# Start-up schedule: filler matmuls on the tensor engine before the attention loop, and unit 1's down projection spread further into the first trip

A Trainium2 kernel in raw Bass, reviewed for correctness before it was run.

## The reference

~~~python
import numpy as np
import jax
import jax.numpy as jnp
def _softmax(x, axis=-1):
    return jax.nn.softmax(x, axis=axis)
def _gelu(x):
    return jax.nn.gelu(x, approximate=True)
def _silu(x):
    return jax.nn.silu(x)
def _sigmoid(x):
    return jax.nn.sigmoid(x)
def _layernorm(x, axis=-1, eps=1e-05):
    m = jnp.mean(x, axis=axis, keepdims=True)
    v = jnp.var(x, axis=axis, keepdims=True)
    return (x - m) / jnp.sqrt(v + eps)
def _scatter_add(tgt, idx, src, axis=0):
    return tgt.at[idx].add(src)
def _segment_sum(src, seg, n):
    return jax.ops.segment_sum(src, seg, n)
kernel_name = 'mk_recurrent_d1_jaxref_r8_2fecbe'
def setup_inputs(seed: int=0):
    np.random.seed(seed)
    _w = jnp.asarray
    def _L0_attn_setup():
        import jax, jax.numpy as jnp
        import numpy as np
        D = 128
        H = 16
        HD = D // H
        EPS = 1e-06
        def rms_norm(x, w):
            xf = x.astype(jnp.float32)
            rms = jnp.sqrt(jnp.mean(xf * xf, axis=-1, keepdims=True) + EPS)
            return (xf / rms * w.astype(jnp.float32)).astype(x.dtype)
        key = jax.random.key(seed)
        ks = jax.random.split(key, 6)
        B, S = (2, 256)
        x = jax.random.normal(ks[0], (B, S, D), dtype=jnp.float32)
        Wqkv = jax.random.normal(ks[1], (3 * D, D), dtype=jnp.float32) * (1.0 / np.sqrt(D))
        bqkv = jax.random.normal(ks[2], (3 * D,), dtype=jnp.float32) * 0.02
        Wproj = jax.random.normal(ks[3], (D, D), dtype=jnp.float32) * (1.0 / np.sqrt(D))
        bproj = jax.random.normal(ks[4], (D,), dtype=jnp.float32) * 0.02
        qn_w = jnp.ones((HD,), dtype=jnp.float32)
        kn_w = jnp.ones((HD,), dtype=jnp.float32)
        return {'x': x, 'Wqkv': Wqkv, 'bqkv': bqkv, 'Wproj': Wproj, 'bproj': bproj, 'qn_w': qn_w, 'kn_w': kn_w}
    _L0_attn_in = _L0_attn_setup()
    def _L0_ffn_setup():
        import jax, jax.numpy as jnp
        import numpy as np
        DIM = 128
        HIDDEN = 384
        SCALE = 1.0 / 127.0
        def _dequant(w_int, dtype):
            return w_int.astype(dtype) * jnp.asarray(SCALE, dtype)
        key = jax.random.key(seed)
        k_x, k_g, k_u, k_d = jax.random.split(key, 4)
        x = jax.random.normal(k_x, (4, 256, DIM), dtype=jnp.float32)
        w_gate = jax.random.randint(k_g, (HIDDEN, DIM), -127, 128, dtype=jnp.int32)
        w_up = jax.random.randint(k_u, (HIDDEN, DIM), -127, 128, dtype=jnp.int32)
        w_down = jax.random.randint(k_d, (DIM, HIDDEN), -127, 128, dtype=jnp.int32)
        return {'x': x, 'w_gate': w_gate, 'w_up': w_up, 'w_down': w_down}
    _L0_ffn_in = _L0_ffn_setup()
    _d = {'L0_attn_x': _L0_attn_in['x'], 'L0_attn_Wqkv': _L0_attn_in['Wqkv'], 'L0_attn_bqkv': _L0_attn_in['bqkv'], 'L0_attn_Wproj': _L0_attn_in['Wproj'], 'L0_attn_bproj': _L0_attn_in['bproj'], 'L0_attn_qn_w': _L0_attn_in['qn_w'], 'L0_attn_kn_w': _L0_attn_in['kn_w'], 'L0_ffn_w_gate': _L0_ffn_in['w_gate'], 'L0_ffn_w_up': _L0_ffn_in['w_up'], 'L0_ffn_w_down': _L0_ffn_in['w_down']}
    _x0 = _d['L0_attn_x']
    _d['L0_attn_x'] = jax.random.normal(jax.random.fold_in(jax.random.key(seed), 1), (4, 1024, 128), dtype=_x0.dtype)
    del _x0
    return _d
def reference(L0_attn_x, L0_attn_Wqkv, L0_attn_bqkv, L0_attn_Wproj, L0_attn_bproj, L0_attn_qn_w, L0_attn_kn_w, L0_ffn_w_gate, L0_ffn_w_up, L0_ffn_w_down):
    def _L0_attn_ref(x, Wqkv, bqkv, Wproj, bproj, qn_w, kn_w):
        import jax, jax.numpy as jnp
        import numpy as np
        D = 128
        H = 16
        HD = D // H
        EPS = 1e-06
        def rms_norm(x, w):
            xf = x.astype(jnp.float32)
            rms = jnp.sqrt(jnp.mean(xf * xf, axis=-1, keepdims=True) + EPS)
            return (xf / rms * w.astype(jnp.float32)).astype(x.dtype)
        B, S, _ = x.shape
        qkv = x @ Wqkv.T + bqkv
        qkv = qkv.reshape(B, S, 3, H, HD)
        q, k, v = (qkv[:, :, 0], qkv[:, :, 1], qkv[:, :, 2])
        q = rms_norm(q, qn_w)
        k = rms_norm(k, kn_w)
        q = q.transpose(0, 2, 1, 3)
        k = k.transpose(0, 2, 1, 3)
        v = v.transpose(0, 2, 1, 3)
        scale = 1.0 / np.sqrt(HD)
        scores = jnp.einsum('bhsd,bhtd->bhst', q, k) * scale
        attn = jax.nn.softmax(scores, axis=-1)
        out = jnp.einsum('bhst,bhtd->bhsd', attn, v)
        out = out.transpose(0, 2, 1, 3).reshape(B, S, D)
        return out @ Wproj.T + bproj
    def _L0_ffn_ref(x, w_gate, w_up, w_down):
        import jax, jax.numpy as jnp
        import numpy as np
        DIM = 128
        HIDDEN = 384
        SCALE = 1.0 / 127.0
        def _dequant(w_int, dtype):
            return w_int.astype(dtype) * jnp.asarray(SCALE, dtype)
        wg = _dequant(w_gate, x.dtype)
        wu = _dequant(w_up, x.dtype)
        wd = _dequant(w_down, x.dtype)
        gate = jnp.einsum('bsd,hd->bsh', x, wg)
        up = jnp.einsum('bsd,hd->bsh', x, wu)
        h = jax.nn.silu(gate) * up
        return jnp.einsum('bsh,dh->bsd', h, wd)
    x = L0_attn_x
    xn = _layernorm(x, axis=-1)
    s = _L0_attn_ref(xn, L0_attn_Wqkv, L0_attn_bqkv, L0_attn_Wproj, L0_attn_bproj, L0_attn_qn_w, L0_attn_kn_w)
    g = _silu(_L0_ffn_ref(xn, L0_ffn_w_gate, L0_ffn_w_up, L0_ffn_w_down))
    x = x + s * g
    return x
_drawn_inputs = setup_inputs
def setup_inputs(seed=0):
    import zlib
    import numpy as np
    out = dict(_drawn_inputs(seed))
    spreads = {'L0_attn_qn_w': (1.0, 0.2), 'L0_attn_kn_w': (1.0, 0.2)}
    factors = {}
    for name, (base, spread) in spreads.items():
        noise = np.random.default_rng([zlib.crc32(name.encode()), seed]).standard_normal(out[name].shape)
        drawn = base * np.exp(spread * noise) if base else spread * noise
        out[name] = jnp.asarray(drawn.astype(out[name].dtype))
    for name, factor in factors.items():
        out[name] = (out[name] * factor).astype(out[name].dtype)
    return out
~~~

## The kernel before

This version passed the check below.

Parts that the change does not touch are left out, as marked.

~~~python
from contextlib import ExitStack
import concourse.bass as bass
from concourse import mybir
F32 = mybir.dt.float32
BF16 = mybir.dt.bfloat16
I32 = mybir.dt.int32
U32 = mybir.dt.uint32
ALU = mybir.AluOpType
ACT = mybir.ActivationFunctionType
AX_X = mybir.AxisListType.X
AX_XY = mybir.AxisListType.XY
P = 128
D = 128
H = 16
HD = D // H
HIDDEN = 384
HC = HIDDEN // P
B, S = 4, 1024
UNIT = 512
T = UNIT // P
UNITS = B * S // UNIT
QUADS = H // 4
KT = S // P
STEPS = QUADS * KT
GROUPS = 2 * STEPS
PARTS = 3
ROWS = PARTS * PARTS * HD
KROWS = ROWS + PARTS
SRING = 3
PRING = 8
VW = 32
BLOCKS = UNIT // VW
LN_EPS = 1e-5
RMS_EPS = 1e-6
W_SCALE = 1.0 / 127.0
SCORE_SCALE = HD ** -0.5
SAFE_BOUND = 60.0
RSQRT_MAGIC = 1597463007.0
POST_JOBS = [(2, "proj", 0)]
PREP_JOBS = [(7, "qkv", 0), (8, "qkv", 1), (9, "qkv", 2), (10, "qkv", 3)]
FFN_JOBS = [(4, "gate", 0), (5, "gate", 1), (6, "gate", 2), (12, "up", 0), (14, "up", 1), (16, "up", 2),
            (26, "down", 0)]
DOWN_STEPS = {20: 0, 22: 1, 24: 2, 26: 3}
X_T_STEP, K_T_STEP, K_SPLIT_STEP, Q_T_STEP, Q_SPLIT_STEP = 1, 17, 19, 21, 25
GENERAL_JOBS = [(0, "xT", 0)] + [(1 + t, "qkv", t) for t in range(T)] + [(5, "kT", 1), (6, "qT", 0)]
FIRST_JOBS = [(0, "xT", 0)] + [(1 + t, "qkv", t) for t in range(T)] + [(5, "qT", 0), (6, "kT", 1), (7, "down", 0), (8, "down", 1)]
SECOND_JOBS = GENERAL_JOBS
TANH_GATE_GROUP = 16
TANH_Y_GROUP = 60
LATE_TANH_GROUP = 8
LATE_G2_STEP = 6
X_STATS_STEPS = (26, 28, 29)
RMS_STEPS = {11: (0, 1), 12: (2,), 13: (3, 4)}
class Jobs:
    def __init__(self, jobs, before):
        self.order = [(name, arg) for _, name, arg in sorted(jobs)]
        self.steps = [step for step, _, _ in sorted(jobs)]
        self.before = before
    def free(self, name, arg=0):
        return self.before + self.order.index((name, arg))
    def filled(self, name, arg=0):
        return self.before + self.order.index((name, arg)) + 1
    def at(self, step):
        return [job for job, s in zip(self.order, self.steps) if s == step]
def jobs_of(post, prep, before):
    return Jobs(POST_JOBS * post + (PREP_JOBS + FFN_JOBS) * prep, before)
N_GENERAL, N_POST, N_FIRST = len(GENERAL_JOBS), len(POST_JOBS), len(FIRST_JOBS)
N_NEXT = len(PREP_JOBS) + len(FFN_JOBS)
LAST_JOBS = Jobs(POST_JOBS, N_FIRST + (UNITS - 2) * N_NEXT + (UNITS - 1) * N_POST)
def slot_of(g):
    return 1 if g == GROUPS - 1 else g % SRING
def last_user(g):
    slot = slot_of(g)
    return next(k for k in range(g - 1, g - 6, -1) if slot_of(k % GROUPS) == slot)
def attention_ffn(nc, x, WqkvT, bqkv, WprojT, bproj, qn_w, kn_w, w_gateT, w_upT, w_downT, out, force_general=False):
    with ExitStack() as ctx:
        def sb(name, shape, dt=F32):
            return ctx.enter_context(nc.sbuf_tensor(name, shape, dt))
        def sem(name):
            return ctx.enter_context(nc.semaphore(name))
        q_rows = nc.dram_tensor("q_rows", (UNITS, H, HD, PARTS, UNIT), BF16, kind="Internal").ap()
        k_rows = nc.dram_tensor("k_rows", (B, PARTS, HD, H, S), BF16, kind="Internal").ap()
        shifts = nc.dram_tensor("shifts", (UNITS, PARTS, H, UNIT), BF16, kind="Internal").ap()
        scores = ctx.enter_context(nc.psum_tensor("scores", [P, SRING, 2, 512], F32))
        heads_o = ctx.enter_context(nc.psum_tensor("heads_o", [P, UNIT], F32))
        misc = ctx.enter_context(nc.psum_tensor("misc", [P, 512], F32))
        x_all = sb("x_all", [P, UNITS * T, D])
        g2_all = sb("g2_all", [P, UNITS * T, D])
        v_all = sb("v_all", [P, UNITS * T, D])
        k_ring = sb("k_ring", [KROWS, QUADS, 4, S], BF16)
        q_ring = sb("q_ring", [KROWS, QUADS, 4, UNIT], BF16)
        v_ring = sb("v_ring", [P, QUADS, KT, 4, VW])
        probs = sb("probs", [P, PRING, 2, UNIT])
        ident = sb("ident", [P, P])
        wqkv = sb("wqkv", [P, 3 * D])
        bqkv_b = sb("bqkv_b", [P, 3 * D])
        wproj = sb("wproj", [P, D])
        bproj_b = sb("bproj_b", [P, D])
        norm_w = sb("norm_w", [P, 2])
        norm_rows = sb("norm_rows", [1, 2, HD])
        bound = sb("bound", [1, HD + 2])
        unsafe = sb("unsafe", [1, 1], I32)
        w_ffn = sb("w_ffn", [P, 3, HIDDEN])
        early = probs[:].rearrange("p a b c -> p (a b c)")
        w_int = early[:, 0:3 * HIDDEN].bitcast(I32).rearrange("p (w h) -> p w h", w=3)
        zero_words = UNITS * PARTS * H * UNIT // P // 2
        zeros = early[:, 3 * HIDDEN:3 * HIDDEN + zero_words]
# ... lines 108 to 128 left out
        class Workspace:
            def __init__(self, tag, room, bank, n, parts=None):
                self.bank = bank
                self.xn = room(tag + "xn", [P, T, D])
                self.xT = room(tag + "xT", [P, UNIT])
                self.qk = room(tag + "qk", [P, T, 2 * D])
                self.sq = room(tag + "sq", [P, T, 2 * D])
# ... lines 136 to 155 left out
        class Sems:
            def __init__(self, tag, early=0):
                self.early = early
                self.filled = sem(tag + "filled")
                self.free = sem(tag + "free")
                self.xn_ready = sem(tag + "xn_ready")
                self.sq_ready = sem(tag + "sq_ready")
# ... lines 163 to 169 left out
        def tile(name, shape, dt=F32):
            return sb(name, shape, dt)[:]
        misc_ap = misc[:]
        first_ws = Workspace("a_", tile, misc_ap, 0)
        second_ws = Workspace("b_", early_room, scores[:, 0, 0, :], 1, second_parts)
        assert early_at[0] <= PRING * 2 * UNIT
# ... lines 176 to 181 left out
        ffn_filled = sem("ffn_filled")
        ffn_free = sem("ffn_free")
        xT_ready = sem("xT_ready")
        full_ready = sem("full_ready")
# ... lines 186 to 217 left out
        K_STORED = PARTS * 16
        Q_STORED = 16
        W_DMAS = 4
        FFN_DMAS = 5
        HEAD_DMAS = 2 * PARTS
        KQ_DMAS = 2 * PARTS + 1
        ENGINES = 5
# ... lines 225 to 230 left out
        def run_bodies(engine, body):
            before = N_FIRST
            body(0, jobs_of(0, 1, before), post=False, prep=True, first=True)
            before += N_NEXT
            step = N_NEXT + N_POST
            with engine.Fori(0, UNITS - 3) as k:
                body(k + 1, jobs_of(1, 1, k * step + before), post=True, prep=True, first=False)
            before += (UNITS - 3) * step
            with engine.Fori(0, 2) as k:
                body(k + UNITS - 2, jobs_of(1, 0, k * N_POST + before), post=True, prep=False, first=False)
        first_jobs, second_jobs = Jobs(FIRST_JOBS, 0), Jobs(SECOND_JOBS, 0)
        def general_path(engine, run):
            engine.wait_ge(bound_ready, 1)
# ... lines 244 to 248 left out
        def _(sp):
# ... lines 250 to 290 left out
            def run_general():
# ... lines 292 to 299 left out
                with sp.Fori(0, UNITS) as u:
                    with sp.Fori(0, H) as h:
# ... lines 302 to 306 left out
                        for a in range(PARTS):
                            sp.dma_start(dst[:, a, :], shift_parts[:, a, :], allow_slow_non_contiguous=True
                                         ).then_inc(g_stored, 16)
                sp.wait_ge(g_stored, (UNITS * H + 1) * PARTS * 16)
# ... lines 311 to 331 left out
            load_k(0, slice(0, 4), 0, 4, kq_loaded[0])
            load_quads(0, range(1, QUADS), first=True)
            store_q(1, 0, second_ws, second)
            def body(i, jobs, post, prep, first):
# ... lines 336 to 352 left out
        def _(pool):
            nc.gpsimd.memset(ident[:], 0.0).then_inc(ident_zero, 1)
            pool.wait_ge(ident_zero, 1)
            nc.gpsimd.affine_select(out=ident[:], in_=ident[:], compare_op=ALU.not_equal, fill=1.0, base=0,
                                    pattern=[[-1, P]], channel_multiplier=1).then_inc(ident_ready, 1)
            pool.wait_ge(ident_ready, 1)
# ... lines 359 to 365 left out
            def square(jobs, ws, s):
                pool.wait_ge(s.free, jobs.filled("qkv", T - 1) + s.early)
                nc.gpsimd.tensor_tensor(ws.sq, ws.qk, ws.qk, ALU.mult).then_inc(s.sq_ready, 1)
            def norm(m, p, ws, s):
# ... lines 370 to 402 left out
            pool.wait_ge(ones_set, 1)
            pool.wait_ge(main.free, first_jobs.filled("qkv", T - 1))
            pool.wait_ge(second.free, second_jobs.filled("qkv", T - 1))
            load_v(0, first=True)
            norm(0, 0, first_ws, main)
            norm(1, 0, second_ws, second)
# ... lines 409 to 419 left out
            run_bodies(pool, body)
        @block.tensor
        def _(pe):
            def transposed(bank, tiles):
                for t, tile in enumerate(tiles):
                    last = nc.tensor.transpose(bank[:, t * P:(t + 1) * P], tile, ident[:])
                return last
            def prep_job(name, arg, p, jobs, ws, s):
                halves = [job for job, _ in jobs.order if job in ("kT", "qT")]
                need(pe, s.free, jobs.free(name, arg) + s.early)
                if name == "xT":
                    pe.wait_ge(s.xn_ready, p + 1)
                    last = transposed(ws.bank, [ws.xn[:, t, :] for t in range(T)])
                elif name == "qkv":
                    last = nc.tensor.matmul(ws.bank[:, 0:3 * D], ws.xT[:, arg * P:(arg + 1) * P], wqkv[:],
                                            start=True, stop=True)
                else:
                    pe.wait_ge(s.qkn_ready, 2 * p + 1 + halves.index(name))
                    last = transposed(ws.bank, [ws.qkn[:, t, arg * D:(arg + 1) * D] for t in range(T)])
                last.then_inc(s.filled, 1)
            def ffn_job(name, arg, i, jobs):
                need(pe, main.free, jobs.free(name, arg))
                if (name, arg) == ("gate", 0):
                    pe.wait_ge(xT_ready, i + 1)
                w = w_ffn[:, 0 if name == "gate" else 1, arg * P:(arg + 1) * P]
                nc.tensor.matmul(misc_ap, w, first_ws.xT, start=True, stop=True).then_inc(main.filled, 1)
            def down(tiles, jobs, arg=0):
                if tiles[0] == 0:
                    pe.wait_ge(main.free, jobs.free("down", arg))
                for t in tiles:
                    for c in range(HC):
                        last = nc.tensor.matmul(misc[:, t * D:(t + 1) * D], gate[:, c, t * P:(t + 1) * P],
                                                w_ffn[:, 2, c * D:(c + 1) * D], start=c == 0, stop=c == HC - 1)
                if tiles[-1] == T - 1:
                    last.then_inc(main.filled, 1)
            def project(i, jobs):
                need(pe, main.free, jobs.free("proj"))
                pe.wait_ge(attn_ready, i)
                for t in range(T):
                    last = nc.tensor.matmul(misc[:, t * D:(t + 1) * D], attnT[:, t * P:(t + 1) * P], wproj[:],
                                            start=True, stop=True)
                last.then_inc(main.filled, 1)
            pe.wait_ge(ident_ready, 1)
            pe.wait_ge(w_loaded, W_DMAS * 16)
            def run_general():
                with pe.Fori(0, UNITS) as u:
                    jobs = Jobs(GENERAL_JOBS, u * N_GENERAL)
                    for name, arg in jobs.order:
                        prep_job(name, arg, u, jobs, first_ws, general)
                with pe.Fori(0, UNITS * H) as n:
                    pe.wait_ge(g_loaded, (n + 1) * (HEAD_DMAS * 16))
                    for t in range(T):
                        if t < 2:
                            pe.wait_ge(g_shift, n + 1)
                        else:
                            pe.wait_ge(g_max, n * T + t - 1)
                        for half in range(2):
                            last = nc.tensor.matmul(scores[:, t % 2, half, :], q_ring[0:ROWS, 0, 0, t * P:(t + 1) * P],
                                                    k_ring[0:ROWS, 0, 0, half * 512:(half + 1) * 512],
                                                    start=True, stop=True)
                        last.then_inc(g_scores, 1)
                pe.drain().then_inc(g_over, 1)
            general_path(pe, run_general)
            def first_job(name, arg):
                prep_job(name, arg, 0, first_jobs, first_ws, main)
            def second_job(name, arg):
                prep_job(name, arg, 0, second_jobs, second_ws, second)
            def early_hidden(unit, which, banks):
                for c in range(HC):
                    last = nc.tensor.matmul(banks[c], w_ffn[:, which, c * P:(c + 1) * P],
                                            (first_ws, second_ws)[unit].xT, start=True, stop=True)
                last.then_inc(ffn_filled, 1)
            gates = [gate_banks[:, c, :] for c in range(HC)]
            first_job("xT", 0)
            second_job("xT", 0)
            for t in range(T):
                first_job("qkv", t)
                second_job("qkv", t)
            pe.wait_ge(w_ready, 1)
            early_hidden(0, 0, gates)
            early_hidden(0, 1, up_banks)
            first_job("qT", 0)
            second_job("kT", 1)
            first_job("kT", 1)
            pe.wait_ge(ffn_free, 1)
            early_hidden(1, 0, gates)
            second_job("qT", 0)
            pe.wait_ge(ffn_free, 2)
            down(range(T), first_jobs)
            early_hidden(1, 1, up_banks)
            pe.wait_ge(ffn_free, 4)
            down([0, 1], first_jobs, 1)
            def score_group(g, i, first):
                q, t, pair = g // (2 * KT), g // 2 % KT, g % 2
                if first and g == 0:
                    pe.wait_ge(second.free, N_GENERAL)
                if g % (2 * KT) == 0:
                    pe.wait_ge(kq_loaded[q], (i + 1) * (KQ_DMAS * 16))
                if not first or last_user(g) >= 0:
                    pe.wait_ge(probs_ready, i * GROUPS + last_user(g) + 1)
                for k in range(2):
                    j = 2 * pair + k
                    last = nc.tensor.matmul(scores[:, slot_of(g), k, :], k_ring[:, q, j, t * P:(t + 1) * P],
                                            q_ring[:, q, j, :], start=True, stop=True)
                last.then_inc(scores_ready, 1)
            def weigh_v(n, i):
                q, t = n // KT, n % KT
                if t == 0:
                    pe.wait_ge(v_loaded[q], i + 1)
                    need(pe, o_free, i * QUADS + q)
                pe.wait_ge(probs_ready, i * GROUPS + 2 * n + 2)
                for j in range(4):
                    last = nc.tensor.matmul(heads_o[j * VW:(j + 1) * VW, :], v_ring[:, q, t, j, :],
                                            probs[:, (2 * n + j // 2) % PRING, j % 2, :],
                                            start=t == 0, stop=t == KT - 1)
                last.then_inc(probs_used, 1)
            def body(i, jobs, post, prep, first):
                score_group(0, i, first)
                for n in range(STEPS):
                    score_group(2 * n + 1, i, first)
                    if not prep and n < STEPS - 1:
                        score_group(2 * n + 2, i, first)
                    if n > 0:
                        weigh_v(n - 1, i)
                    elif post:
                        weigh_v(STEPS - 1, i - 1)
                    if prep and n < STEPS - 1:
                        score_group(2 * n + 2, i, first)
                    for name, arg in jobs.at(n):
                        if (n, name, arg) in PREP_JOBS:
                            prep_job(name, arg, i + 1, jobs, first_ws, main)
                        elif name == "proj":
                            project(i, jobs)
                        elif name != "down":
                            ffn_job(name, arg, i, jobs)
                    if prep and n in DOWN_STEPS:
                        down([DOWN_STEPS[n]], jobs)
                    if first and n < 2:
                        down([2 + n], first_jobs, 1)
            run_bodies(pe, body)
            weigh_v(STEPS - 1, UNITS - 1)
            project(UNITS, LAST_JOBS)
        @block.scalar
        def _(act):
            act.dma_start(norm_rows[0:1, 0, :], qn_w[0:1, 0:HD]).then_inc(norm_loaded, 16)
            act.dma_start(norm_rows[0:1, 1, :], kn_w[0:1, 0:HD]).then_inc(norm_loaded, 16)
            act.dma_start(wqkv[:], WqkvT).then_inc(w_loaded, 16)
            act.dma_start(bqkv_b[:], bqkv.partition_broadcast(P)).then_inc(w_loaded, 16)
            act.dma_start(norm_w[:, 0:1], qn_w.rearrange("a p -> p a")).then_inc(w_loaded, 16)
            act.dma_start(norm_w[:, 1:2], kn_w.rearrange("a p -> p a")).then_inc(w_loaded, 16)
            act.dma_start(w_int[:, 0, :], w_gateT).then_inc(ffn_loaded, 16)
            act.dma_start(w_int[:, 1, :], w_upT).then_inc(ffn_loaded, 16)
            act.dma_start(w_int[:, 2, :], w_downT).then_inc(ffn_loaded, 16)
            act.dma_start(wproj[:], WprojT).then_inc(ffn_loaded, 16)
            act.dma_start(bproj_b[:], bproj.partition_broadcast(P)).then_inc(ffn_loaded, 16)
            def run_general():
                act.drain().then_inc(g_over, 1)
            general_path(act, run_general)
            def square(jobs, ws, s):
                act.wait_ge(s.free, jobs.filled("qkv", T - 1))
                nc.scalar.activation(ws.sq, ws.qk, ACT.Square).then_inc(s.sq_ready, 1)
            def early_gate_tanh(unit):
                act.wait_ge(ffn_filled, 2 * unit + 1)
                need(act, ffn_free, 2 * unit)
                nc.scalar.activation(tanh_gate[:], gate_banks, ACT.Tanh, scale=0.5).then_inc(gate_tanh_done, 1)
            def gate_tanh(jobs):
                act.wait_ge(main.free, jobs.filled("gate", HC - 1))
                nc.scalar.activation(tanh_gate[:], gate[:], ACT.Tanh, scale=0.5).then_inc(gate_tanh_done, 1)
            def y_tanh(jobs, arg=0):
                act.wait_ge(main.free, jobs.filled("down", arg))
                nc.scalar.activation(tanh_y[:], y[:], ACT.Tanh, scale=0.5).then_inc(y_tanh_done, 1)
            def first_part(n, m, ws):
                act.wait_ge(full_ready, n + 1)
                nc.scalar.activation(ws.parts[:, m, 0, :], ws.full, ACT.Copy).then_inc(part_ready, 1)
            square(first_jobs, first_ws, main)
            square(second_jobs, second_ws, second)
            early_gate_tanh(0)
            for n, (m, ws) in enumerate(((0, first_ws), (1, second_ws), (1, first_ws), (0, second_ws))):
                if n == 3:
                    early_gate_tanh(1)
                first_part(n, m, ws)
            y_tanh(first_jobs)
            act.wait_ge(second.q_split, 1)
            def body(i, jobs, post, prep, first):
                for g in range(GROUPS):
                    if g == TANH_GATE_GROUP and prep:
                        gate_tanh(jobs)
                    if g == LATE_TANH_GROUP and first:
                        y_tanh(first_jobs, 1)
                    if g == TANH_Y_GROUP and prep:
                        y_tanh(jobs)
                    act.wait_ge(scores_ready, i * GROUPS + g + 1)
                    if not first or g >= PRING:
                        act.wait_ge(probs_used, i * STEPS + (g - PRING) // 2 + 1)
                    nc.scalar.activation(probs[:, g % PRING, :, :], scores[:, slot_of(g), :, :], ACT.Exp,
# ... lines 615 to 617 left out
        def _(dve):
# ... lines 619 to 675 left out
            def transposed_x():
                transposed(first_ws.xT, first_ws.xn)
                dve.drain().then_inc(xT_ready, 1)
            def transposed_qk(m, p):
# ... lines 680 to 691 left out
            def weighted(m, ws):
                return nc.vector.tensor_scalar(ws.full, ws.bank, norm_w[:, m:m + 1], None, ALU.mult)
            def other_parts(m, ws, early_k=False):
                nc.vector.tensor_tensor(ws.rest, ws.full, ws.parts[:, m, 0, :], ALU.subtract)
# ... lines 696 to 700 left out
                return nc.vector.tensor_tensor(ws.parts[:, m, 2, :], ws.rest, ws.parts[:, m, 1, :], ALU.subtract)
            def split(m, ws, free, done):
                weighted(m, ws).then_inc(free, 1)
                dve.drain()
                nc.vector.tensor_copy(ws.parts[:, m, 0, :], ws.full)
                dve.drain()
                other_parts(m, ws).then_inc(done, 1)
            def prep_job(name, arg, u, p, jobs, ws, s):
                dve.wait_ge(s.filled, jobs.filled(name, arg))
                if name == "xT":
                    nc.vector.tensor_copy(ws.xT, ws.bank).then_inc(s.free, 1)
                elif name == "qkv":
                    nc.vector.tensor_tensor(ws.qk[:, arg, :], ws.bank[:, 0:2 * D], bqkv_b[:, 0:2 * D], ALU.add)
                    nc.vector.tensor_tensor(v_all[:, bass.ds(u * T + arg, 1), :],
                                            ws.bank[:, 2 * D:3 * D].unsqueeze(1),
                                            bqkv_b[:, 2 * D:3 * D].unsqueeze(1), ALU.add).then_inc(s.free, 1)
                elif name == "kT":
                    need(dve, s.k_stored, (p + s.early) * K_STORED)
                    split(arg, ws, s.free, s.k_split)
                else:
                    need(dve, s.q_stored, (p + s.early) * Q_STORED)
                    split(arg, ws, s.free, s.q_split)
            def ffn_job(name, arg, u, jobs):
                dve.wait_ge(main.filled, jobs.filled(name, arg))
                if name == "gate":
                    nc.vector.tensor_copy(gate[:, arg, :], misc_ap).then_inc(main.free, 1)
                elif name == "up":
                    dve.wait_ge(gate_tanh_done, u + 1)
                    nc.vector.scalar_tensor_tensor(tanh_gate[:, arg, :], tanh_gate[:, arg, :], 1.0, gate[:, arg, :],
                                                   ALU.add, ALU.mult)
                    dve.drain()
                    nc.vector.scalar_tensor_tensor(gate[:, arg, :], tanh_gate[:, arg, :], 0.5, misc_ap,
                                                   ALU.mult, ALU.mult).then_inc(main.free, 1)
                else:
                    nc.vector.tensor_copy(y[:], misc_ap).then_inc(main.free, 1)
            def early_gates(unit):
                dve.wait_ge(gate_tanh_done, unit + 1)
                nc.vector.scalar_tensor_tensor(tanh_gate[:], tanh_gate[:], 1.0, gate_banks, ALU.add, ALU.mult
                                               ).then_inc(ffn_free, 1)
                dve.drain()
            def early_ups(unit):
                dve.wait_ge(ffn_filled, 2 * unit + 2)
                for c in range(HC):
                    last = nc.vector.scalar_tensor_tensor(gate[:, c, :], tanh_gate[:, c, :], 0.5, up_banks[c],
                                                          ALU.mult, ALU.mult)
                last.then_inc(ffn_free, 1)
            def gate_of_y(u):
                dve.wait_ge(y_tanh_done, u + 1)
# ... lines 749 to 763 left out
            def join(i, jobs):
# ... lines 765 to 767 left out
                nc.vector.tensor_tensor(joined_t, misc[:].rearrange("p (t c) -> p t c", t=T),
                                        bproj_b[:].unsqueeze(1).broadcast_to([P, T, D]), ALU.add
                                        ).then_inc(main.free, 1)
                dve.drain()
                nc.vector.scalar_tensor_tensor(joined_t, joined_t, 0.5, g2_all[:, tiles, :], ALU.mult, ALU.mult)
# ... lines 773 to 779 left out
            nc.vector.tensor_reduce(bound[0:1, HD:HD + 1], bound[0:1, 0:HD], AX_X, ALU.max,
                                    apply_absolute_value=True)
            dve.drain()
            nc.vector.tensor_scalar(bound[0:1, HD + 1:HD + 2], bound[0:1, HD:HD + 1],
# ... lines 784 to 790 left out
            def run_general():
                dve.wait_ge(w_loaded, W_DMAS * 16)
                nc.vector.engine_nop().then_inc(general.free, 1)
                nc.vector.engine_nop().then_inc(g_shift, 1)
                dve.wait_ge(x_rest, (UNITS - 2) * 16)
# ... lines 796 to 810 left out
                    dve.drain()
                    dve.wait_ge(g_stored, (n + 1) * (PARTS * 16))
                    nc.vector.tensor_scalar(shift_parts[:, 0, :], row_max[:], -1.0, None, ALU.mult)
                    dve.drain()
                    nc.vector.scalar_tensor_tensor(shift_rest[:], row_max[:], -1.0, shift_parts[:, 0, :],
                                                   ALU.mult, ALU.subtract)
                    dve.drain()
                    nc.vector.tensor_copy(shift_parts[:, 1, :], shift_rest[:])
                    dve.drain()
                    nc.vector.tensor_tensor(shift_parts[:, 2, :], shift_rest[:], shift_parts[:, 1, :],
                                            ALU.subtract).then_inc(g_shift, 1)
                dve.drain().then_inc(g_over, 1)
            general_path(dve, run_general)
            def first_job(name, arg):
                prep_job(name, arg, 0, 0, first_jobs, first_ws, main)
            def second_job(name, arg):
                prep_job(name, arg, 1, 0, second_jobs, second_ws, second)
            def early_weighted(name, m, jobs, ws, s):
                dve.wait_ge(s.filled, jobs.filled(name, m))
                weighted(m, ws).then_inc(s.free, 1)
                dve.drain().then_inc(full_ready, 1)
            def early_parts(n, m, ws, done):
                dve.wait_ge(part_ready, n + 1)
                other_parts(m, ws, early_k=m == 1).then_inc(done, 1)
                dve.drain()
            norm_x(0, first_ws, main)
            norm_x(1, second_ws, second)
            dve.wait_ge(w_loaded, W_DMAS * 16)
            first_job("xT", 0)
            second_job("xT", 0)
            for t in range(T):
                first_job("qkv", t)
                second_job("qkv", t)
            sum_squares(0, first_ws, main)
            sum_squares(0, second_ws, second)
            nc.vector.tensor_scalar(rs_x[:], rs_t[:], 1.0 / HD, RMS_EPS, ALU.mult, ALU.add)
            dve.drain()
            rsqrt(rs_x[:], rs_y[:], rs_t[:])
            nc.vector.engine_nop().then_inc(main.rms_ready, 1)
            nc.vector.engine_nop().then_inc(second.rms_ready, 1)
            early_gates(0)
            early_weighted("qT", 0, first_jobs, first_ws, main)
            early_weighted("kT", 1, second_jobs, second_ws, second)
            early_parts(0, 0, first_ws, main.q_split)
            early_weighted("kT", 1, first_jobs, first_ws, main)
            early_ups(0)
            early_parts(2, 1, first_ws, main.k_split)
            early_gates(1)
            dve.wait_ge(second.k_split, 1)
            early_weighted("qT", 0, second_jobs, second_ws, second)
            ffn_job("down", 0, 0, first_jobs)
            early_ups(1)
            gate_of_y(0)
            dve.wait_ge(x_rest, (UNITS - 2) * 16)
            x_sums(range(2 * T, 3 * T))
            x_rsqrt(range(2 * T, 3 * T))
            ffn_job("down", 1, 1, first_jobs)
            def body(i, jobs, post, prep, first):
                for n in range(STEPS):
                    if n == 0 and post:
                        take_heads(QUADS - 1, i - 1)
                    if n == 0 and prep:
                        norm_x(i + 2, first_ws, main)
                        dve.drain()
                    if n and n % KT == 0:
                        if n == KT and first:
                            dve.wait_ge(second.k_stored, K_STORED)
                            dve.wait_ge(second.q_stored, Q_STORED)
                        take_heads(n // KT - 1, i)
                    for name, arg in jobs.at(n):
                        if (n, name, arg) in PREP_JOBS:
                            prep_job(name, arg, i + 2, i + 1, jobs, first_ws, main)
                        elif name == "proj":
                            join(i, jobs)
                        else:
                            ffn_job(name, arg, i + 2, jobs)
                    if prep and n == X_T_STEP:
                        transposed_x()
                    elif prep and n == K_T_STEP:
                        transposed_qk(1, i + 1)
                    elif prep and n == K_SPLIT_STEP:
                        split_transposed(1, main.k_stored, (i + 1) * K_STORED, main.k_split)
                    elif prep and n == Q_T_STEP:
                        transposed_qk(0, i + 1)
                    elif prep and n == Q_SPLIT_STEP:
                        split_transposed(0, main.q_stored, (i + 1) * Q_STORED, main.q_split)
                    if n in RMS_STEPS and prep:
                        for piece in RMS_STEPS[n]:
                            rms(piece, i + 1, main)
                    if first and n == LATE_G2_STEP:
                        gate_of_y(1)
                    if first and n in X_STATS_STEPS:
                        half = (UNITS - 3) * T // 2
                        if n == X_STATS_STEPS[0]:
                            x_sums(range(3 * T, 3 * T + half))
                        elif n == X_STATS_STEPS[1]:
                            x_sums(range(3 * T + half, UNITS * T))
                        else:
                            x_rsqrt(range(3 * T, UNITS * T))
                if prep:
                    gate_of_y(i + 2)
            run_bodies(dve, body)
            take_heads(QUADS - 1, UNITS - 1)
            join(UNITS, LAST_JOBS)
def kernel(**inputs):
    import numpy as np
    import concourse.bacc as bacc
    from concourse.bass_utils import run_bass_kernel_spmd
    w_down = inputs["L0_ffn_w_down"]
    laid_out = {
        "x": inputs["L0_attn_x"],
        "WqkvT": inputs["L0_attn_Wqkv"].T,
        "bqkv": inputs["L0_attn_bqkv"],
        "WprojT": np.asarray(inputs["L0_attn_Wproj"]).T.reshape(QUADS, 4, HD, D).transpose(1, 0, 2, 3).reshape(D, D),
        "bproj": inputs["L0_attn_bproj"],
        "qn_w": np.tile(np.asarray(inputs["L0_attn_qn_w"]), H)[None, :],
        "kn_w": np.tile(np.asarray(inputs["L0_attn_kn_w"]), H)[None, :],
        "w_gateT": inputs["L0_ffn_w_gate"].T,
        "w_upT": inputs["L0_ffn_w_up"].T,
        "w_downT": np.asarray(w_down).reshape(D, HC, P).transpose(2, 1, 0).reshape(P, HC * D),
    }
    nc = bacc.Bacc("TRN2", target_bir_lowering=False, num_devices=1)
    arrays, args = {}, []
    for name, a in laid_out.items():
        a = np.ascontiguousarray(a)
        arrays[f"in_{name}"] = a
        args.append(nc.dram_tensor(f"in_{name}", a.shape, mybir.dt.from_np(a.dtype), kind="ExternalInput").ap())
    out = nc.dram_tensor("out_0", (B, S, D), F32, kind="ExternalOutput").ap()
    attention_ffn(nc, *args, out)
    r = run_bass_kernel_spmd(nc, [arrays], core_ids=[0])
    return r.results[0]["out_0"]
~~~

## The change

The change keeps the PE array busy through the waits of the start-up phase, so that its clock does not fall back before the score matmuls begin. Seven throwaway matmuls of `ident` against `first_ws.xT` go into PSUM banks whose contents have already been consumed. Unit 1's down projection now leaves only tile 0 before the loop and issues tiles 1 to 3 in steps 0 to 2 of the first body. The vector engine's copy of that result moves to step 2 (`LATE_Y_STEP`), so the vector engine can enter the body without waiting for it.

~~~diff
--- before.py
+++ after.py
@@ -47,8 +47,9 @@
 SECOND_JOBS = GENERAL_JOBS
 TANH_GATE_GROUP = 16
 TANH_Y_GROUP = 60
 LATE_TANH_GROUP = 8
+LATE_Y_STEP = 2
 LATE_G2_STEP = 6
 X_STATS_STEPS = (26, 28, 29)
 RMS_STEPS = {11: (0, 1), 12: (2,), 13: (3, 4)}
 class Jobs:
@@ -488,8 +489,11 @@
                 for c in range(HC):
                     last = nc.tensor.matmul(banks[c], w_ffn[:, which, c * P:(c + 1) * P],
                                             (first_ws, second_ws)[unit].xT, start=True, stop=True)
                 last.then_inc(ffn_filled, 1)
+            def keep_warm(n, bank):
+                for _ in range(n):
+                    nc.tensor.matmul(bank, ident[:], first_ws.xT, start=True, stop=True)
             gates = [gate_banks[:, c, :] for c in range(HC)]
             first_job("xT", 0)
             second_job("xT", 0)
             for t in range(T):
@@ -497,8 +501,10 @@
                 second_job("qkv", t)
             pe.wait_ge(w_ready, 1)
             early_hidden(0, 0, gates)
             early_hidden(0, 1, up_banks)
+            pe.wait_ge(main.free, first_jobs.free("qT"))
+            keep_warm(5, misc_ap)
             first_job("qT", 0)
             second_job("kT", 1)
             first_job("kT", 1)
             pe.wait_ge(ffn_free, 1)
@@ -506,10 +512,12 @@
             second_job("qT", 0)
             pe.wait_ge(ffn_free, 2)
             down(range(T), first_jobs)
             early_hidden(1, 1, up_banks)
+            pe.wait_ge(ffn_free, 3)
+            keep_warm(2, gates[0])
             pe.wait_ge(ffn_free, 4)
-            down([0, 1], first_jobs, 1)
+            down([0], first_jobs, 1)
             def score_group(g, i, first):
                 q, t, pair = g // (2 * KT), g // 2 % KT, g % 2
                 if first and g == 0:
                     pe.wait_ge(second.free, N_GENERAL)
@@ -553,10 +561,10 @@
                         elif name != "down":
                             ffn_job(name, arg, i, jobs)
                     if prep and n in DOWN_STEPS:
                         down([DOWN_STEPS[n]], jobs)
-                    if first and n < 2:
-                        down([2 + n], first_jobs, 1)
+                    if first and n < 3:
+                        down([1 + n], first_jobs, 1)
             run_bodies(pe, body)
             weigh_v(STEPS - 1, UNITS - 1)
             project(UNITS, LAST_JOBS)
         @block.scalar
@@ -863,9 +871,8 @@
             gate_of_y(0)
             dve.wait_ge(x_rest, (UNITS - 2) * 16)
             x_sums(range(2 * T, 3 * T))
             x_rsqrt(range(2 * T, 3 * T))
-            ffn_job("down", 1, 1, first_jobs)
             def body(i, jobs, post, prep, first):
                 for n in range(STEPS):
                     if n == 0 and post:
                         take_heads(QUADS - 1, i - 1)
@@ -896,8 +903,10 @@
                         split_transposed(0, main.q_stored, (i + 1) * Q_STORED, main.q_split)
                     if n in RMS_STEPS and prep:
                         for piece in RMS_STEPS[n]:
                             rms(piece, i + 1, main)
+                    if first and n == LATE_Y_STEP:
+                        ffn_job("down", 1, 1, first_jobs)
                     if first and n == LATE_G2_STEP:
                         gate_of_y(1)
                     if first and n in X_STATS_STEPS:
                         half = (UNITS - 3) * T // 2
~~~

## The check

The check is the build for the chip, then a run in the instruction-level simulator with its race detector on. The run must end, and the outputs must be finite and agree with the reference within bounds. The ways it can end:

A. it passes
B. a data race: two accesses to the same memory (SBUF, PSUM or DRAM) that nothing orders, a PSUM bank conflict among them
C. a semaphore race: a wait that different increments can meet, or an increment or clear that is not ordered with a wait and can change what the wait sees
D. deadlock or hang: instructions wait on each other for ever, whether the build finds the cycle, the simulator stops, or the run times out
E. NaN or inf turns up in an output or on the way
F. wrong values: finite, but they differ from the reference by more than the check allows
G. a read of memory that was never written or still holds another tile's data, or an access out of bounds
H. the build refuses the kernel: no space, an operand or instruction that the hardware rules do not allow, or a check of the builder such as low-precision accumulation
I. the chip stops the program with an error

## The review, before the run

**Semaphore counts.** `FIRST_JOBS` gives `free("qT")` = 5, `free("down", 1)` = 8 and `filled("down", 1)` = 9. The new `pe.wait_ge(main.free, first_jobs.free("qT"))` waits for 5, meaning xT plus four qkv jobs. `keep_warm` increments nothing, so no count shifts. Tile 3 in step 2 still gives the ninth `main.filled`, and the moved `ffn_job("down", 1, 1, first_jobs)` still gives the ninth `main.free`.

**Deadlock.** ACT stops at group 8 in `y_tanh(first_jobs, 1)` until `main.free` is 9. DVE supplies that at step 2, after PE finishes its step 2. PE needs at most `probs_ready` 4 by then, for `score_group(6)` and `weigh_v(1)`, and ACT has produced up to 8. The gate job at PE step 4 needs `main.free` 9 and `xT_ready` 1. PE's other waits there reach only `probs_ready` 8. No cycle.

**misc bank.** The five fillers start after DVE's read of qkv 3. The qT transposes overwrite them in PE order. Tiles 0 to 3 of the late down write disjoint columns, and no other job uses misc before step 4. Safe.

**gates[0].** `ffn_free` reaches 3 when `early_gates(1)` finishes, and that waited for the ACT tanh of the same banks. `early_ups(1)` reads `up_banks`, which are other banks. Score groups overwrite later on the same engine. Safe.

**gate, y, tanh_y.** `gate` is next written at DVE step 4, after the wait for `main.filled` 9. `y` is rewritten at step 2, after `gate_of_y(0)` has waited for `y_tanh_done`. `tanh_y` is rewritten only after `main.free` 9. Safe.

**first_ws.xT.** This deserves the least trust. Every filler reads it as the moving operand.
- The first five are covered: `first_job("qT", 0)` follows them on PE, and DVE waits for its `main.filled` (6) in `early_weighted`.
- The last two, `keep_warm(2, gates[0])`, run after `early_hidden(1, 1, up_banks)`, which made the last `ffn_filled` increment (4).

DVE rewrites the buffer in body 0 at step 1: `transposed(first_ws.xT, first_ws.xn)`. Its waits on PE before that point are:
- `main.filled` 8 in `ffn_job("down", 0, 0, ...)`, sent before those fillers;
- `ffn_filled` 4 in `early_ups(1)`, also sent before them;
- `second.filled` for qT, earlier still.

`gate_of_y(0)` waits on an ACT result that needs only `main.free` 8. `x_rest` counts input loads. The first `take_heads` comes at step 8. `norm_x(2, ...)` is partly hidden, but it consumes x and its statistics and has no evident reason to wait for PE.

PE's first increment after the fillers is `scores_ready` from group 0. Nothing visible on DVE depends on it before step 1. The waits `pe.wait_ge(ffn_free, 3)` and `(ffn_free, 4)` order DVE before PE, the wrong direction.

The old code had no such late read. It also had DVE wait for `main.filled` 9 before entering the body, and that increment would have come after the fillers. Moving the wait to step 2 puts it one step after the overwrite. So PE's read and DVE's write of `first_ws.xT` have no semaphore path between them. The Trainium skill's architecture overview says the engines run in parallel and synchronize only through semaphores.

In time the fillers probably end well before the transpose, since DVE first does `early_ups(1)`, the y gate, the x sums and a norm. The filler results are also discarded, so values should stay right. A detector based on ordering should still report the pair. The remaining doubt is a wait in the omitted helpers, or a detector that looks only at actual overlap.

**Shapes and numerics.** The fillers multiply a 128×128 fp32 `ident` by a 128×512 operand into one bank, with `start=True, stop=True`. This is legal, and nothing consumes the product.

A 17%, B 77%, C 1%, D 2%, E 0.5%, F 1%, G 0.5%, H 0.5%, I 0.5%.

Forecast: B.

## The result

The version failed with a data race.

~~~text
RaceCondition: Single-core race (core 0)
WRITE(a_xT) without proper synchronization with prior op READ(a_xT) which is PE instruction #63, but this WRITE is only synchronized with PE instructions through #61.
Prior Instruction I-1135 :  PE Matmult out=[dt.float32@scores_set+512:[[3072, 128], [1, 512]]] in=[dt.float32@a_xT_set:[[512, 128], [1, 512]], dt.float32@ident_set:[[128, 128], [1, 128]]] start_tensor_calc=True stop_tensor_calc=True tile_size=(128, 128) tile_position=(0, 0) 
Current Instruction I-4218 : DVE StreamTranspose out=[dt.float32@a_xT_set:[[512, 32], [128, 4], [1, 32]]] in=[dt.float32@a_xn_set:[[512, 32], [128, 4], [1, 32]]] 
~~~

## The repair

A later version passed the same check. Against the failing version:

~~~diff
--- before.py
+++ after.py
@@ -486,30 +486,30 @@
             def second_job(name, arg):
                 prep_job(name, arg, 0, second_jobs, second_ws, second)
             def early_hidden(unit, which, banks):
                 for c in range(HC):
                     last = nc.tensor.matmul(banks[c], w_ffn[:, which, c * P:(c + 1) * P],
                                             (first_ws, second_ws)[unit].xT, start=True, stop=True)
                 last.then_inc(ffn_filled, 1)
             def keep_warm(n, bank):
                 for _ in range(n):
-                    nc.tensor.matmul(bank, ident[:], first_ws.xT, start=True, stop=True)
+                    nc.tensor.matmul(bank[:, 0:3 * D], ident[:], wqkv[:], start=True, stop=True)
             gates = [gate_banks[:, c, :] for c in range(HC)]
             first_job("xT", 0)
             second_job("xT", 0)
             for t in range(T):
                 first_job("qkv", t)
                 second_job("qkv", t)
             pe.wait_ge(w_ready, 1)
             early_hidden(0, 0, gates)
             early_hidden(0, 1, up_banks)
             pe.wait_ge(main.free, first_jobs.free("qT"))
-            keep_warm(5, misc_ap)
+            keep_warm(7, misc_ap)
             first_job("qT", 0)
             second_job("kT", 1)
             first_job("kT", 1)
             pe.wait_ge(ffn_free, 1)
             early_hidden(1, 0, gates)
             second_job("qT", 0)
             pe.wait_ge(ffn_free, 2)
             down(range(T), first_jobs)
             early_hidden(1, 1, up_banks)
~~~

## Which parts matter

Each of these was run through the same check:

- only the part of the repair at lines 495 to 495 (from `nc.tensor.matmul(bank, ident[:], first_ws.xT, start=True, stop=True)`) of the failing version: passed the check
- only the part of the repair at lines 506 to 506 (from `keep_warm(5, misc_ap)`) of the failing version: failed with a data race, as before

## Why

**The fault.** `keep_warm` issues `nc.tensor.matmul(bank, ident[:], first_ws.xT, start=True, stop=True)` with no increment. The tool names `first_ws.xT` as `a_xT`. The second batch, `keep_warm(2, gates[0])`, is the last PE work that reads it before the loop. Nothing tells the vector engine, before its write at step 1, that this read has finished.

**Counting the PE instructions.** Count transposes and matmuls only, starting at 1:
- two xT jobs: 1 to 8
- eight qkv jobs: 9 to 16
- `early_hidden(0, 0, gates)` and `early_hidden(0, 1, up_banks)`: 17 to 22
- `keep_warm(5, misc_ap)`: 23 to 27
- qT, kT, kT (four transposes each): 28 to 39
- `early_hidden(1, 0, gates)`: 40 to 42
- second qT: 43 to 46
- `down(range(T), first_jobs)`, 4 × 3 matmuls: 47 to 58
- `early_hidden(1, 1, up_banks)`: 59 to 61
- `keep_warm(2, gates[0])`: 62 and 63

By this count, #61 carries the fourth `ffn_filled` increment and #63 is the second of the two late fillers. The operands agree: the read takes `a_xT` and `ident`, and the output lies in `scores` rather than `misc`.

**The vector engine's side.** The last PE increment it waits for before body 0 is `ffn_filled` 4, in `early_ups(1)`. That covers PE through #61, as the message says. At step 1 (`X_T_STEP`) of that body, `transposed(first_ws.xT, first_ws.xn)` writes the buffer; this is the reported DVE StreamTranspose. The PE waits `ffn_free` 3 and 4 order DVE before PE, so they do not help.

The removed line `ffn_job("down", 1, 1, first_jobs)` before the body used to wait for `main.filled` 9. That wait would have covered the fillers, because the increment comes later on PE. The change moves it to `LATE_Y_STEP` = 2, one step after the overwrite. The fault is therefore a new late reader combined with a postponed wait.

The first five fillers read the same buffer but are ordered: `first_job("qT", 0)` follows them on PE, and DVE waits for its `main.filled`.

**The repair.** The cure is the changed matmul, which now reads `wqkv[:]` into `bank[:, 0:3 * D]`. Alone, this line passed the check. It removes the read of `first_ws.xT`, so the step-1 write has no late filler to wait for. The visible code loads `wqkv` by one DMA, which PE awaits through `w_loaded`, and never writes it again. The narrower output slice matches the 384 columns of `wqkv`. This removes the hazard itself; the report is not merely hidden.

Changing 5 to 7 in `keep_warm(5, misc_ap)` has nothing to do with the race: alone, it failed as before. Its likely purpose is to keep the filler time similar, since 7 × 384 = 2688 columns against 5 × 512 = 2560.

**Not settled.** The message speaks of missing order; it does not show that the two accesses overlapped in time. No run shows whether moving the late copy's wait back before the body, while keeping the old operand, would also pass (not run). Part of the DVE code is left out, but the message itself rules out a later wait hidden there.

## On a chip

By the code, no wrong result should follow on a chip: the late fillers' product is never consumed, score groups overwrite that bank with `start=True`, and a reader cannot damage the DVE write, whose consumers wait for `xT_ready`. The missing order is real all the same, because the Trainium skill's architecture overview says engines synchronize only through semaphores. No chip run is shown.

## The review in hindsight

The review was right about the letter, the buffer and the pair of accesses. The deciding step was to list every wait of the vector engine on PE before `transposed(first_ws.xT, first_ws.xn)` and place each against the fillers: "`ffn_filled` 4 in `early_ups(1)`, also sent before them". That is the "through #61" of the message.

It also separated the covered batch of five from the uncovered batch of two, and saw that moving the `main.filled` 9 wait to step 2 took away the order that would have saved the code. Its judgement that values should stay right agrees with the code.

It left room for a detector that looks only at overlap in time. The message is worded in terms of synchronization, which removes that doubt for this case. There is no real flaw. Counting the PE instructions would have given 61 and 63 in advance, but the forecast did not need them.

## What to carry to other kernels

An instruction whose result is thrown away still reads its operands, so list the next writer of each operand and find an increment that cannot fire before that read has completed and on which the writer waits before it writes. When a wait is moved later in a schedule, check every buffer its engine writes between the old place and the new one, since the wait may have ordered more than the data it is named for. For filler work, choose operands that nobody rewrites: here that one change passed the check, while changing the filler count alone did not.
